# A change to a kernel

A Trainium2 kernel in raw Bass. Each change is traced through the code before it is run; then its result is given, and at the end why.

## The inputs

The reference program's inputs, by name, type and shape:

~~~text
L0_attn_a_x: float32 [4, 512, 512]
L0_attn_a_Wq: float32 [512, 512]
L0_attn_a_Wk: float32 [512, 128]
L0_attn_a_Wv: float32 [512, 128]
L0_attn_a_Wo: float32 [512, 512]
L0_attn_b_Wq: float32 [512, 512]
L0_attn_b_bq: float32 [512]
L0_attn_b_Wk: float32 [512, 512]
L0_attn_b_bk: float32 [512]
L0_attn_b_Wv: float32 [512, 512]
L0_attn_b_bv: float32 [512]
L0_attn_b_Wo: float32 [512, 512]
L0_attn_b_bo: float32 [512]
L0_ffn_gate_q: int32 [1376, 512]
L0_ffn_gate_scale: float32 [1376]
L0_ffn_gate_A: float32 [512, 32]
L0_ffn_gate_B: float32 [32, 1376]
L0_ffn_up_q: int32 [1376, 512]
L0_ffn_up_scale: float32 [1376]
L0_ffn_up_A: float32 [512, 32]
L0_ffn_up_B: float32 [32, 1376]
L0_ffn_down_q: int32 [512, 1376]
L0_ffn_down_scale: float32 [512]
L0_ffn_down_A: float32 [1376, 32]
L0_ffn_down_B: float32 [32, 512]
~~~

## The kernel

This version passes the check below. Parts that the changes do not touch are left out, as marked.

~~~python
from contextlib import ExitStack
import numpy as np
import concourse.bass as bass
from concourse import mybir
F32 = mybir.dt.float32
F32R = mybir.dt.float32r
BF16 = mybir.dt.bfloat16
F16 = mybir.dt.float16
I32 = mybir.dt.int32
ALU = mybir.AluOpType
ACT = mybir.ActivationFunctionType
AX_X = mybir.AxisListType.X
# ... lines 13 to 16 left out
HEADS, HD = 32, 16
# ... lines 18 to 31 left out
QUADS = HEADS // QUAD
MASKED = -1.0e30
PAIRS = HEADS // 2
class Signal:
    def __init__(self, sem, per_batch, credit=0):
        self.sem, self.per_batch, self.credit = sem, per_batch, credit
    def at(self, b, k):
        return b * self.per_batch + (k + self.credit)
class Phase:
# ... lines 41 to 47 left out
    def __exit__(self, *failed):
        if failed[0] is None:
# ... lines 50 to 55 left out
class Ring:
    def __init__(self, ctx, phase, nc, name, uses, slots, columns, slot_of=None, early=None):
        self.slots = slots
        self.psum = ctx.enter_context(nc.psum_tensor(f"{name}_ring", [P, slots, columns], F32))
        slot_of = slot_of or {u: i % slots for i, u in enumerate(uses)}
# ... lines 61 to 64 left out
        ahead = [0] * slots
        if early:
            s, n = self.place[early]
            ahead[s] = count[s] - n
        self.filled = [Signal(phase.semaphore(f"{name}_psum{s}_filled"), count[s], ahead[s])
                       for s in range(self.slots)]
        self.freed = [Signal(phase.semaphore(f"{name}_psum{s}_freed"), count[s], 1 + ahead[s])
# ... lines 72 to 108 left out
class Norm:
    def __init__(self, ctx, phase, nc, name, identf, x_dram):
        sb = lambda n, s, d: ctx.enter_context(nc.sbuf_tensor(f"{name}_{n}", s, d))
        sem = lambda n: phase.semaphore(f"{name}_{n}")
        self.ring = Ring(ctx, phase, nc, f"{name}_norm", [f"X{t}" for t in range(NT)], 2, D)
# ... lines 114 to 136 left out
    def statistics(self, dve, b, t):
        dve.wait_ge(self.loaded[t].sem, self.loaded[t].at(b, 16))
        dve.bn_stats(self.stats[:, t, :], self.x[:, t, :]).then_inc(self.stats_made.sem, 1)
        dve.wait_ge(self.stats_made.sem, self.stats_made.at(b, t + 1))
        dve.sem_inc(self.stats_seen, 1)
        dve.bn_aggr(self.mv[:, t, :], self.stats[:, t, :]).then_inc(self.aggregated.sem, 1)
        dve.wait_ge(self.aggregated.sem, self.aggregated.at(b, t + 1))
        dve.tensor_scalar(self.var[:, t:t + 1], self.mv[:, t, 1:2], EPS, None, ALU.add)\
           .then_inc(self.var_made.sem, 1)
    def root(self, pool, b, t):
        pool.wait_ge(self.var_made.sem, self.var_made.at(b, t + 1))
        pool.tensor_tensor(self.rstd[:, t:t + 1], self.var[:, t:t + 1], self.power[:], ALU.pow)\
            .then_inc(self.rstd_made.sem, 1)
    def normalise(self, dve, b, t):
        dve.wait_ge(self.rstd_made.sem, self.rstd_made.at(b, t + 1))
        if t >= 2:
            self.ring.read(dve, b, f"X{t - 2}")
        dve.tensor_scalar(self.xn[:, t % 2, :], self.x[:, t, :], self.mv[:, t, 0:1],
                          self.rstd[:, t:t + 1], ALU.subtract, ALU.mult).then_inc(self.normed.sem, 1)
    def transpose(self, pe, b, t):
        out = self.ring.take(pe, b, f"X{t}")
        pe.wait_ge(self.normed.sem, self.normed.at(b, t + 1))
        for f in range(KD):
            mm = pe.transpose(out[:, f * P:(f + 1) * P], self.xn[:, t % 2, f * P:(f + 1) * P],
                              self.identf[:])
        mm.then_inc(self.ring.is_filled(f"X{t}"), 1)
    def split_hi(self, act, b, t):
        src = self.ring.read(act, b, f"X{t}").rearrange("p (f t) -> p f t", f=KD)
        act.copy(self.xt[:, 0, :, t * P:(t + 1) * P], src).then_inc(self.hi_made.sem, 1)
    def split_lo(self, dve, b, t):
        src = self.ring.read(dve, b, f"X{t}").rearrange("p (f t) -> p f t", f=KD)
        dve.wait_ge(self.hi_made.sem, self.hi_made.at(b, t + 1))
        tok = slice(t * P, (t + 1) * P)
        dve.tensor_tensor(self.xt[:, 1, :, tok], src, self.xt[:, 0, :, tok].bitcast(F32), ALU.subtract)\
           .then_inc(self.ring.is_free(f"X{t}"), 1)
def passes(pe, out, pairs, start=True, stop=True):
    for i, (w, x) in enumerate(pairs):
        mm = pe.matmul(out, w, x, start=start and i == 0, stop=stop and i == len(pairs) - 1)
    return mm
class Timetable:
    SUB = 5
    def __init__(self, units, plan, head, n_parts):
        self.units, self.n_parts = units, n_parts
        self.cut = self.SUB * (PAIRS // units)
        end = self.SUB * PAIRS
        line = lambda b, lo, hi: [(b, j // self.SUB, j % self.SUB) for j in range(lo, hi)]
        self.plan = plan
        pure = max(head) + n_parts + 2
        self.head = ([None] * pure + line(0, 0, self.cut), dict(head))
        self.head[1].update({pure + j: [(k, bb, u, t) for k, bb, u, t in plan.get(j, []) if bb == 0]
                             for j in range(self.cut)})
        body = line(0, self.cut, end) + line(1, 0, self.cut)
        tasks = {}
        for pos, (b, s, i) in enumerate(body):
            tasks[pos] = [(k, b + bb, u, t) for k, bb, u, t in plan.get(s * self.SUB + i, [])]
        self.body = (body, tasks)
        n = end - self.cut
        last = {p: [x for x in tasks[p] if x[1] == 0] for p in range(n)}
        last[n + 1] = [("F", 0, 0, QUADS - 1)]
        last[n + 3] = [("C", 0, 0, KD - 1)]
        for t in range(NT):
            last[n + 5 + t] = [("O", 0, 0, t)]
        self.tail = (body[:n] + [None] * 10, last)
    def names(self, region):
        out = []
        for pos in range(len(region[0])):
            out += [(kind, u, t, 0) for kind, _, u, t in region[1].get(pos, []) if kind != "T"]
            out += [("T", u, t, p) for _, u, t, p in self.turned(region, pos)]
        return out
    def turned(self, region, pos, lag=0):
        return [(bb, u, t, p) for p in range(self.n_parts)
                for _, bb, u, t in self.started(region, pos, lag + p, "T")]
    @staticmethod
    def started(region, pos, lag, *kinds):
        return [x for x in region[1].get(pos - lag, []) if x[0] in kinds]
class Banks:
    def __init__(self, phase, name, psum, n, table):
# ... lines 214 to 216 left out
        before = [0] * n
        for key, region, times in (("head", table.head, 1), ("body", table.body, BATCH - 1),
                                   ("tail", table.tail, 1)):
            names = table.names(region)
            per = [len(range(i, len(names), n)) for i in range(n)]
            self.base[key] = (list(before), per)
            self.places[key] = {u: (i % n, i // n) for i, u in enumerate(names)}
            before = [x + times * p for x, p in zip(before, per)]
    def _at(self, where, use):
        key, b = where
        bank, nth = self.places[key][use]
        base, per = self.base[key]
        return bank, b * per[bank] + (base[bank] + nth)
# ... lines 230 to 240 left out
    def all_emptied(self, eng, where, uses, take=None):
        skip = None if take is None else self.places[where[0]][take][0]
# ... lines 243 to 250 left out
def attention(nc, phase, name, consts, x_dram, y_dram, w_dram, kv_heads, units, plan, head,
              rope_dram=None, bias_dram=None, biassel_dram=None):
    identf, identb, mask_qk = consts
    rope, biased = rope_dram is not None, bias_dram is not None
    rep = HEADS // kv_heads
    HU, KU = HEADS // units, kv_heads // units
    NQ, NKV = HU * HD, KU * HD
    NU = NQ + 2 * NKV
    OO = units * NU
    WN = OO + D
    NST = HU + KU
    TPARTS = -(-NST // 8)
    STEPS = PAIRS // units
    SUB = Timetable.SUB
    EW = 512
    QPU = QUADS // units
    XB = NT if rope else 2
    MAXIMA, TASKS = (3, 2) if rope else (2, 3)
    table = Timetable(units, plan, head, TPARTS)
    HI, LO = 0, 1
    SLOT_HI, SLOT_MID, Q_LO, K_LO = 2, 3, 5, 1
    with ExitStack() as ctx:
        sb = lambda n, s, d: ctx.enter_context(nc.sbuf_tensor(f"{name}_{n}", s, d))
        sem = lambda n: phase.semaphore(f"{name}_{n}")
        scores = ctx.enter_context(nc.psum_tensor(f"{name}_scores", [P, 2, EW], F32))
        maxima = ctx.enter_context(nc.psum_tensor(f"{name}_maxima", [P, MAXIMA, EW], F32))
        av = ctx.enter_context(nc.psum_tensor(f"{name}_av", [P, EW], F32))
        banks = Banks(phase, name, ctx.enter_context(nc.psum_tensor(f"{name}_tasks", [P, TASKS, 512], F32)),
                      TASKS, table)
# ... lines 280 to 299 left out
        region = sb("region", [P, 2 * 2 * SUB * EW], F32)
        probs = region[:].rearrange("p (q i n) -> p q i n", q=2, i=2 * SUB)
        wraw = region[:, 0:KD * WN].rearrange("p (f n) -> p f n", f=KD)
        if rope:
            trig = sb("trig", [P, NT, 2, HD], F32)
            turned = sb("turned", [P, 2, NQ + NKV], F32)
        if biased:
            biasraw, biashi = (region[:, KD * WN + i * D:KD * WN + (i + 1) * D] for i in range(2))
            selraw = region[:, KD * WN + 2 * D:KD * WN + 2 * D + (units + 1) * P + 1]
            bias = sb("bias", [P, D], F32R)
            sel = sb("sel", [P, units + 1, P], F32R)
# ... lines 311 to 315 left out
        UT = units * NT
# ... lines 317 to 335 left out
        cut_off = Signal(sem("cut_off"), SUB * PAIRS)
        nmax_chain = Signal(sem("nmax_chain"), 3 * PAIRS)
        nmax_split = Signal(sem("nmax_split"), PAIRS, 1)
        CHUNKS = SUB * PAIRS // 2
        scores_filled = [Signal(sem(f"scores{i}_filled"), CHUNKS) for i in range(2)]
        scores_freed = [Signal(sem(f"scores{i}_freed"), CHUNKS, 1) for i in range(2)]
        MB = 6 // MAXIMA
        maxima_filled = [Signal(sem(f"maxima{i}_filled"), MB * PAIRS) for i in range(MAXIMA)]
        maxima_freed = [Signal(sem(f"maxima{i}_freed"), MB * PAIRS, 1) for i in range(MAXIMA)]
        av_made = Signal(sem("av_made"), QUADS, 4)
        av_copied = Signal(sem("av_copied"), QUADS, 1)
        rows_filled = Signal(sem("rows_filled"), PAIRS, 1)
        rows_made = Signal(sem("rows_made"), PAIRS)
        rden_made = Signal(sem("rden_made"), QUADS)
        def head_at(kind):
            return [pos for pos, tasks in head.items() if any(x[0] == kind for x in tasks)]
        def split_cols(ap):
            return ap.rearrange("p (h d) -> p h d", d=HD)
        def unit(s):
            return s // STEPS
        def heads(s, i):
            h = 2 * (s % STEPS) + i
            return h, HU + h // rep, h // rep
        def stack_out(copy, eng, where, u, t, p):
            n = min(8, NST - 8 * p)
            src = banks.read(eng, where, ("T", u, t, p)).bitcast(BF16)[0:STK, 0:n * P]
            copy(stacks[0:STK, u % 2, 8 * p:8 * p + n, t * P:(t + 1) * P],
                 src.rearrange("p (h t) -> p h t", t=P)).then_inc(banks.is_free(where, ("T", u, t, p)), 1)
        if rope:
            MAXIMA_AT = ((2, (0,)), (2, (1,)), (2, (2,)), (2, (3,)), (2, (4, 5)))
        else:
            MAXIMA_AT = ((1, (4, 5)), (1, ()), (2, ()), (2, (0, 1)), (2, (2, 3)))
        FIRST_W = min(head_at("P"))
        OTHER_W = [max(head_at("P")) + 2 + 2 * f for f in range(KD)]
        FIRST = sum(len(ks) for ahead, ks in MAXIMA_AT if ahead == 2)
        TRANSPOSE_AT, ROWS_AT, VALUES_AT = 2, 3, 4
        def following(region, b, s, ahead):
            if s + ahead < PAIRS:
                return b, s + ahead
            return (b + 1, s + ahead - PAIRS) if region is table.body else None
        def preceding(region, b, s, back):
# ... lines 377 to 382 stand in the diff
            for b in range(BATCH - 1):
                part(table.body, ("body", b), b)
            part(table.tail, ("tail", 0), BATCH - 1)
        @block.sync
        def _(sp):
            for i in range(2):
                sp.sem_inc(stored[i].sem, 16)
            def load(b, t):
                sp.wait_ge(xhi_made.sem, xhi_made.at(b, t + 1 - XB))
                sp.dma_start(x[:, t % XB, :], x_dram[b, t]).then_inc(x_loaded[t].sem, 16)
            for t in range(XB):
                load(0, t)
            sp.dma_start(wraw[:, :, 0:NU], w_dram[:, :, 0:NU]).then_inc(first_w_loaded, 16)
            if rope:
                sp.dma_start(trig[:].rearrange("p t a d -> p (t a d)"), rope_dram).then_inc(extra_loaded, 16)
            if biased:
                sp.wait_ge(bias_cleared, 1)
                sp.dma_start(biasraw[0:2 * (units + 1), :], bias_dram).then_inc(extra_loaded, 16)
                sp.dma_start(selraw, biassel_dram).then_inc(extra_loaded, 16)
            def other_weights(fs):
                for f in fs:
                    sp.dma_start(wraw[:, f, NU:WN], w_dram[:, f, NU:WN]).then_inc(w_loaded[f], 16)
            other_weights((0, 1))
            for t in range(XB, NT):
                load(0, t)
            other_weights((2, 3))
            for t in range(NT - XB):
                load(1, t)
            def next_tokens(b, more):
# ... lines 412 to 436 left out
        def _(pool):
# ... lines 438 to 443 left out
                pool.wait_ge(maxima_freed[-1].sem, maxima_freed[-1].at(b, MB * (s + 1)))
                pool.wait_ge(rows_filled.sem, rows_filled.at(b, s - 1))
                pool.sem_inc(waited, 1)
                pool.tensor_copy(np_[:, :, :, 0], nm).then_inc(nmax_chain.sem, 1)
                pool.wait_ge(nmax_chain.sem, nmax_chain.at(b, 3 * s + 1))
                pool.tensor_tensor(nr, nm, np_[:, :, :, 0], ALU.subtract).then_inc(nmax_chain.sem, 1)
                pool.wait_ge(nmax_chain.sem, nmax_chain.at(b, 3 * s + 2))
                pool.sem_inc(waited, 1)
                pool.tensor_copy(np_[:, :, :, 1], nr).then_inc(nmax_chain.sem, 1)
                pool.wait_ge(nmax_chain.sem, nmax_chain.at(b, 3 * s + 3))
                pool.tensor_tensor(np_[:, :, :, 2], nr, np_[:, :, :, 1], ALU.subtract)\
                    .then_inc(nmax_split.sem, 1)
            def causal(b, s, i):
                sbk, nth = (SUB * s + i) % 2, (SUB * s + i) // 2
                chunk = probs[:, s // 2 % 2, SUB * (s % 2) + i, :]
                pool.wait_ge(scores_freed[sbk].sem, scores_freed[sbk].at(b, nth + 1))
                pool.sem_inc(waited, 1)
                for at in ((0,), (0,), (0, 384), (0, 384), (0, 256))[i]:
                    last = pool.affine_select(out=chunk[:, at:at + P], in_=chunk[:, at:at + P],
                                              compare_op=ALU.is_ge, fill=0.0, base=0, pattern=[[1, P]],
                                              channel_multiplier=-1)
                last.then_inc(cut_off.sem, 1)
            def replicate(b, u, t):
                k = u * NT + t
                st = staged[:, t]
                hi, mid = st[:, :, SLOT_HI:SLOT_HI + 1, :], st[:, :, SLOT_MID, :]
                pool.tensor_copy(st[:, 0:HU, 0:2, :], hi[:, 0:HU].broadcast_to([P, HU, 2, HD]))
                pool.tensor_copy(st[:, 0:HU, 4, :], mid[:, 0:HU])
                pool.tensor_copy(st[:, HU:NST, 4:6, :], hi[:, HU:NST].broadcast_to([P, KU, 2, HD]))
# ... lines 473 to 479 stand in the diff
                    for _, bb, u, t in table.started(region, pos, 3 if rope else 2, "P"):
                        k = u * NT + t
                        r = rest[:, k % 2, :]
                        pool.wait_ge(mid_made.sem, mid_made.at(b0 + bb, k + 1))
                        pool.tensor_tensor(staged[:, t, 0:HU, Q_LO, :], split_cols(r[:, 0:NQ]),
                                           staged[:, t, 0:HU, SLOT_MID, :], ALU.subtract)
                        pool.tensor_tensor(staged[:, t, HU:NST, K_LO, :], split_cols(r[:, NQ:NQ + NKV]),
                                           staged[:, t, HU:NST, SLOT_MID, :], ALU.subtract)\
                            .then_inc(low_made.sem, 1)
                        replicate(b0 + bb, u, t)
                    if step is not None:
                        bs, s, i = step
                        ahead, ks = MAXIMA_AT[i]
                        after = following(region, b0 + bs, s, ahead)
                        if 5 in ks and after is not None:
                            split_max(*after)
                        causal(b0 + bs, s, i)
                    elif region is table.head and region[0][pos + 1] is not None:
                        split_max(0, 0)
                        if FIRST == 6:
                            split_max(0, 1)
            whole(pool, part)
        @block.scalar
        def _(act):
            for sems in (banks.freed, [f.sem for f in scores_freed + maxima_freed]):
                for one in sems:
                    act.sem_inc(one, 1)
            act.sem_inc(av_made.sem, 4)
            act.sem_inc(av_copied.sem, 1)
# ... lines 509 to 512 left out
            def first_weights():
                act.wait_ge(first_w_loaded, 16)
                act.copy(w[:, HI, :, 0:NU], wraw[:, :, 0:NU]).then_inc(w_hi_made, 1)
                if biased:
                    act.wait_ge(extra_loaded, 32)
                    act.copy(biashi.bitcast(F32R), biasraw)
                    act.copy(sel[:].rearrange("p a n -> p (a n)"), selraw[:, 0:(units + 1) * P])\
# ... lines 520 to 523 left out
            def copy_context(b, n):
                act.wait_ge(av_made.sem, av_made.at(b, n + 1))
                act.wait_ge(rden_made.sem, rden_made.at(b, n))
                act.copy(avs[:], av[:]).then_inc(av_copied.sem, 1)
            def part(region, where, b0):
                for pos, step in enumerate(region[0]):
                    if region is table.head:
                        if pos == FIRST_W:
                            first_weights()
                        if pos in OTHER_W:
                            other_weights(OTHER_W.index(pos))
                        if pos == OTHER_W[-1] + 1:
                            if biased:
                                act.wait_ge(extra_made, 1)
                            act.wait_ge(w_lo_made, 1 + KD)
                    if step is not None:
                        bs, s, i = step
                        if i == 0 and s % 2 == 1 and (before := preceding(region, b0 + bs, s, 3)) is not None:
                            copy_context(before[0], before[1] // 2)
                    elif region is table.tail and region[0][pos - 1] is not None:
                        copy_context(b0, QUADS - 1)
                    for _, u, t, p in table.turned(region, pos, 1):
                        if p >= 1:
                            stack_out(act.copy, act, where, u, t, p)
                    for kind, bb, _, t in table.started(region, pos, 1, "X", "C"):
                        src = banks.read(act, where, (kind, 0, t, 0))
                        if kind == "X":
                            act.copy(xt[:, HI, :, t * P:(t + 1) * P], src.rearrange("p (f t) -> p f t", f=KD))\
                               .then_inc(xhi_made.sem, 1)
                        else:
                            act.copy(ct[:, HI, t, :], src).then_inc(chi_made.sem, 1)
                    for _, bb, u, t in table.started(region, pos, 1, "P"):
                        psum = banks.read(act, where, ("P", u, t, 0))
                        if not rope:
                            act.copy(staged[:, t, :, SLOT_HI, :], split_cols(psum[:, 0:NQ + NKV]))\
                               .then_inc(qk_hi.sem, 1)
# ... lines 560 to 565 stand in the diff
                            act.wait_ge(roped.sem, roped.at(b0 + bb, k + 1))
                            act.copy(staged[:, t, :, SLOT_HI, :], split_cols(rest[:, k % 2, 0:NQ + NKV]))\
                               .then_inc(qk_hi.sem, 1)
                    for _, bb, u, t in table.started(region, pos, 3 if rope else 2, "P"):
                        k = u * NT + t
                        if rope:
                            act.wait_ge(qk_rest.sem, qk_rest.at(b0 + bb, k + 1))
                        else:
# ... lines 574 to 588 stand in the diff
            dve.memset(power[:], -0.5)
            dve.memset(av[:], 0.0).then_inc(av_cleared, 1)
            if biased:
                dve.memset(biasraw, 0.0).then_inc(bias_cleared, 1)
            def first_weights():
                dve.wait_ge(w_hi_made, 1)
                dve.tensor_tensor(w[:, LO, :, 0:NU], wraw[:, :, 0:NU], w[:, HI, :, 0:NU].bitcast(F32),
                                  ALU.subtract).then_inc(w_lo_made, 1)
                if biased:
                    dve.wait_ge(extra_hi, 1)
                    dve.scalar_tensor_tensor(out=bias[:], in0=biashi, scalar=selraw[:, (units + 1) * P:],
                                             in1=biasraw, op0=ALU.mult, op1=ALU.add).then_inc(extra_made, 1)
                if rope:
                    dve.wait_ge(extra_loaded, 16)
            def other_weights(f):
                dve.wait_ge(w_hi_made, 2 + f)
                dve.tensor_tensor(w[:, LO, f, NU:WN], wraw[:, f, NU:WN], w[:, HI, f, NU:WN].bitcast(F32),
                                  ALU.subtract).then_inc(w_lo_made, 1)
            def statistics(b, t):
                dve.wait_ge(x_loaded[t].sem, x_loaded[t].at(b, 16))
                dve.bn_stats(stats[:, t, :], x[:, t % XB, :]).then_inc(stats_made.sem, 1)
                dve.wait_ge(stats_made.sem, stats_made.at(b, t + 1))
                dve.sem_inc(stats_seen, 1)
                dve.bn_aggr(mv[:, t, :], stats[:, t, :]).then_inc(aggregated.sem, 1)
                dve.wait_ge(aggregated.sem, aggregated.at(b, t + 1))
                dve.tensor_scalar(var[:, t:t + 1], mv[:, t, 1:2], EPS, None, ALU.add)\
                   .then_inc(var_made.sem, 1)
            def normalise(b, t):
                dve.wait_ge(rstd_made.sem, rstd_made.at(b, t + 1))
                dve.tensor_scalar(x[:, t % XB, :], x[:, t % XB, :], mv[:, t, 0:1], rstd[:, t:t + 1],
                                  ALU.subtract, ALU.mult).then_inc(normed.sem, 1)
# ... lines 620 to 637 left out
            def remainder(where, b, u, t):
                k = u * NT + t
                dst = rest[:, k % 2, 0:NQ + NKV]
                if rope:
# ... lines 642 to 645 left out
                dve.wait_ge(qk_hi.sem, qk_hi.at(b, k + 1))
                dve.tensor_tensor(split_cols(dst), split_cols(src), staged[:, t, :, SLOT_HI, :], ALU.subtract)\
                   .then_inc(qk_rest.sem if rope else banks.is_free(where, ("P", u, t, 0)), 1)
            def reduce_max(b, s, k):
                mb, nth = k % MAXIMA, MB * s + k // MAXIMA
                dve.wait_ge(maxima_filled[mb].sem, maxima_filled[mb].at(b, nth + 1))
                if k == 0:
                    dve.wait_ge(nmax_split.sem, nmax_split.at(b, s - 1))
                nm, h, src = nmax[:, s % 2], k % 2, maxima[:, mb, :]
                if k < 2:
                    dve.tensor_reduce(nm[:, 0, h:h + 1], src[:, 0:P], AX_X, ALU.max, negate=True)
                    last = dve.tensor_reduce(nm[:, 1, h:h + 1], src[:, P:3 * P], AX_X, ALU.max, negate=True)
                else:
                    qt = 1 + k // 2
                    last = dve.tensor_reduce(nm[:, qt, h:h + 1], src[:, 0:(qt + 1) * P], AX_X, ALU.max,
                                             negate=True)
                last.then_inc(maxima_freed[mb].sem, 1)
            def max_rows(b, s):
                dve.wait_ge(rows_filled.sem, rows_filled.at(b, s + 1))
                src = av[MAXROW:MAXROW + 3, :].bitcast(BF16)
                h, _, _ = heads(s, 0)
                dve.tensor_copy(stacks[MAXROW:MAXROW + 3, unit(s) % 2, h:h + 2, :],
                                src.rearrange("p (h t) -> p h t", t=T)).then_inc(rows_made.sem, 1)
            def finish(where, b, n):
                src = banks.read(dve, where, ("F", 0, n, 0)).rearrange("p (g c) -> p g c", c=QROWS)
                dve.reciprocal(rden[:, n % 2, :], src[:, :, HD]).then_inc(rden_made.sem, 1)
                dve.wait_ge(rden_made.sem, rden_made.at(b, n + 1))
                at = n % 2 * QUAD * HD
                dst = cx[:, n // 2 % 2, :, at:at + QUAD * HD].rearrange("p t (h d) -> p t h d", d=HD)
# ... lines 675 to 680 stand in the diff
                        if pos == FIRST_W:
                            first_weights()
                        if pos in OTHER_W:
                            other_weights(OTHER_W.index(pos))
                    if step is not None:
                        bs, s, i = step
# ... lines 687 to 705 stand in the diff
                            src = src.rearrange("p (f t) -> p f t", f=KD)
                            dve.wait_ge(xhi_made.sem, xhi_made.at(b0 + bb, t + 1))
                            lo, hi = xt[:, LO, :, tok], xt[:, HI, :, tok]
                        else:
                            dve.wait_ge(chi_made.sem, chi_made.at(b0 + bb, t + 1))
                            lo, hi = ct[:, LO, t, :], ct[:, HI, t, :]
                        dve.tensor_tensor(lo, src, hi.bitcast(F32), ALU.subtract)\
                           .then_inc(banks.is_free(where, (kind, 0, t, 0)), 1)
                    for _, bb, _, t in table.started(region, pos, 1, "O"):
                        y = banks.read(dve, where, ("O", 0, t, 0))
                        dve.wait_ge(res_loaded[t % 2].sem, res_loaded[t % 2].at(b0 + bb, 16 * (t // 2 + 1)))
                        dve.tensor_tensor(res[:, t % 2, :], y, res[:, t % 2, :], ALU.add)\
                           .then_inc(banks.is_free(where, ("O", 0, t, 0)), 1)
                    for _, bb, u, t in table.started(region, pos, 1, "P"):
                        dve.wait_ge(v_hi.sem, v_hi.at(b0 + bb, u * NT + t + 1))
                        if rope:
                            rotate(where, b0 + bb, u, t)
# ... lines 723 to 728 stand in the diff
                        if region is table.head and region[0][pos + 1] is not None:
                            for k in range(6):
                                reduce_max(0, 0, k)
                            max_rows(0, 0)
                            for k in range(FIRST):
                                reduce_max(0, 1, k)
            whole(dve, part)
        @block.tensor
        def _(pe):
            THREE = ((HI, HI), (LO, HI), (HI, LO))
            pe.wait_ge(ones_set, 2)
            pe.wait_ge(av_cleared, 1)
            def project(out, src, t, c0, n, bias_row):
                tok = slice(t * P, (t + 1) * P)
                pairs = [(src[:, a, f, tok], w[:, c, f, c0:c0 + n]) for f in range(KD) for a, c in THREE]
                if biased:
                    pairs.append((sel[:, bias_row, :], bias[:, 0:n]))
                return passes(pe, out, pairs)
            def block_scores(out, lhs, rhs, mask, diag):
                pe.matmul(out, lhs, rhs, start=True, stop=False, skip_group_check=True)
                return pe.matmul(out[:, diag:diag + P], identb[:], mask[:], start=False, stop=True,
                                 skip_group_check=True)
            def max_scores(b, s, k):
                mb, nth = k % MAXIMA, MB * s + k // MAXIMA
                pe.wait_ge(maxima_freed[mb].sem, maxima_freed[mb].at(b, nth))
                st, (h, hk, _) = stacks[:, unit(s) % 2], heads(s, k % 2)
                for qt in ((0, 1) if k < 2 else (1 + k // 2,)):
                    n, at = (qt + 1) * P, P if qt == 1 else 0
                    mm = block_scores(maxima[:, mb, at:at + n], st[0:STK, h, qt * P:(qt + 1) * P],
# ... lines 758 to 768 left out
            def exp_scores(b, s, i):
                sbk, nth = (SUB * s + i) % 2, (SUB * s + i) // 2
                pe.wait_ge(scores_freed[sbk].sem, scores_freed[sbk].at(b, nth))
# ... lines 772 to 774 left out
                for kb, hh, at in (((0, 0, 0),), ((0, 1, 0),), ((1, 0, 0), (3, 0, 384)),
# ... lines 776 to 778 left out
                    mm = pe.matmul(scores[:, sbk, at:at + n], st[:, hk, kb * P:(kb + 1) * P], st[:, h, kb * P:T],
                                   start=True, stop=True)
                mm.then_inc(scores_filled[sbk].sem, 1)
            def values(b, n, rows_out):
                if rows_out:
                    pe.wait_ge(rows_made.sem, rows_made.at(b, 2 * n + 4))
                pe.wait_ge(cut_off.sem, cut_off.at(b, 2 * SUB * (n + 1)))
                pe.wait_ge(av_copied.sem, av_copied.at(b, n))
                for kb in range(NT):
                    for j in range(QUAD):
                        s, i = 2 * n + j // 2, j % 2
                        chunk, at = ((i, 0), (2 + i, 0), (4, 256 * i), (2 + i, 384))[kb]
                        mm = pe.matmul(av[j * QROWS:j * QROWS + VW, kb * P:T], v[:, unit(s) % 2, kb, heads(s, i)[2], :],
                                       probs[:, n % 2, SUB * (s % 2) + chunk, at:at + T - kb * P],
                                       start=kb == 0, stop=kb == NT - 1)
                mm.then_inc(av_made.sem, 1)
# ... lines 795 to 799 left out
            def transposes(where, b, kind, t):
                out = banks.take(pe, where, (kind, 0, t, 0))
                if kind == "X":
# ... lines 803 to 805 left out
                for i in range(NT):
                    src = x[:, t % XB, i * P:(i + 1) * P] if kind == "X" else cx[:, t % 2, i, :]
                    mm = pe.transpose(out[:, i * P:(i + 1) * P], src, identf[:])
                mm.then_inc(banks.is_filled(where, (kind, 0, t, 0)), 1)
            def part(region, where, b0):
                for pos, step in enumerate(region[0]):
                    if step is not None:
                        bs, s, i = step
                        b = b0 + bs
                        exp_scores(b, s, i)
                        if i == TRANSPOSE_AT and (after := following(region, b, s, 1)) is not None:
                            max_transposes(*after)
                        ahead, ks = MAXIMA_AT[i]
                        if (after := following(region, b, s, ahead)) is not None:
                            if 0 in ks and after[1] % STEPS == 0:
                                banks.all_emptied(pe, where, [("T", unit(after[1]), t, p)
                                                              for t in range(NT) for p in range(TPARTS)])
                            for k in ks:
                                max_scores(*after, k)
                        if i == VALUES_AT and s % 2 == 0 and (before := preceding(region, b, s, 1)) is not None:
                            values(before[0], before[1] // 2, following(region, b, s, 1) is not None)
                    for _, bb, _, n in table.started(region, pos, 0, "F"):
                        pe.wait_ge(av_copied.sem, av_copied.at(b0 + bb, n + 1))
                        context(where, n)
                    for kind, bb, u, t in table.started(region, pos, 0, "X", "C", "P", "O"):
                        bt = b0 + bb
                        if kind in "XC":
                            transposes(where, bt, kind, t)
                        elif kind == "P":
                            out = banks.take(pe, where, ("P", u, t, 0))
                            if u == 0:
                                if region is table.head and t == 0:
# ... lines 838 to 840 left out
                                banks.all_emptied(pe, where, [("X", 0, t, 0)], take=("P", u, t, 0))
                            elif region is table.head and t == 0:
# ... lines 843 to 845 left out
                        else:
                            out = banks.take(pe, where, ("O", 0, t, 0))
                            banks.all_emptied(pe, where, [("C", 0, KD - 1, 0)], take=("O", 0, t, 0))
                            project(out, ct, t, OO, D, units)\
                                .then_inc(banks.is_filled(where, ("O", 0, t, 0)), 1)
                    for bb, u, t, p in table.turned(region, pos):
                        if p == 0:
                            k = u * NT + t
                            pe.wait_ge(replicated.sem, replicated.at(b0 + bb, k + 1))
                            pe.wait_ge(low_made.sem, low_made.at(b0 + bb, k + 1))
# ... lines 856 to 860 left out
                    if step is None:
                        if region is table.head and region[0][pos + 1] is not None:
# ... lines 863 to 869 left out
                        if region is table.tail and region[0][pos - 1] is not None:
                            values(b0, QUADS - 1, False)
            whole(pe, part)
def ffn(nc, phase, name, consts, x_dram, y_dram, gate_dram, up_dram, down_dram, scales_dram, dscale_dram, xa_dram,
# ... lines 874 to 876 left out
    slots = {u: i % 3 for i, u in enumerate(uses)}
# ... lines 878 to 881 left out
    with ExitStack() as ctx:
        sb = lambda n, s, d: ctx.enter_context(nc.sbuf_tensor(f"{name}_{n}", s, d))
        sem = lambda n: phase.semaphore(f"{name}_{n}")
# ... lines 885 to 947 left out
        def _(sp):
# ... lines 949 to 973 left out
            def batch(b, ahead, first=False):
                if ahead and not first:
# ... lines 976 to 990 left out
        def _(pool):
            for t in range(NT):
                norm.root(pool, 0, t)
            def batch(b, ahead):
                for n in range(NI):
# ... lines 996 to 999 left out
                    if ahead and STATS_AT <= n < STATS_AT + NT:
# ... lines 1001 to 1005 left out
        def _(act):
# ... lines 1007 to 1033 left out
            def batch(b, ahead):
                def scale(n, j):
# ... lines 1036 to 1039 left out
                    act.activation(scaled[0:r, j, :], src, ACT.Identity, scale=scales[0:r, j, n:n + 1])\
# ... lines 1041 to 1049 left out
                for n in range(NI + 1):
                    if n < NI:
                        scale(n, 0)
                        scale(n, 1)
# ... lines 1054 to 1056 left out
                if ahead:
                    norm.split_hi(act, b + 1, 0)
                    norm.split_hi(act, b + 1, 1)
                if ahead:
# ... lines 1061 to 1063 left out
                if ahead:
# ... lines 1065 to 1069 left out
        def _(dve):
            norm.setup(dve)
            for t in range(NT + 1):
                if t < NT:
                    norm.statistics(dve, 0, t)
                if t >= 1:
                    norm.normalise(dve, 0, t - 1)
# ... lines 1077 to 1122 left out
            def batch(b, ahead, first=False):
# ... lines 1124 to 1140 left out
                for n in range(NI + 1):
# ... lines 1142 to 1148 left out
                    if ahead and STATS_AT <= n < STATS_AT + NT:
                        norm.statistics(dve, b + 1, n - STATS_AT)
                    if ahead and NORMALISE_AT <= n < NORMALISE_AT + 2:
                        norm.normalise(dve, b + 1, n - NORMALISE_AT)
                if ahead:
                    for t in (0, 1):
                        norm.split_lo(dve, b + 1, t)
                        norm.normalise(dve, b + 1, t + 2)
                if ahead:
# ... lines 1158 to 1161 left out
                if ahead:
# ... lines 1163 to 1183 left out
        def _(pe):
# ... lines 1185 to 1187 left out
            def first_factor(b):
                out = ring.take(pe, b, "A")
                for t in (2, 3):
                    norm.ring.emptied(pe, b + 1, f"X{t}")
# ... lines 1192 to 1195 left out
            def batch(b, ahead, first=False):
# ... lines 1197 to 1212 left out
                def down(out, t, ks):
                    tok = slice(t * P, (t + 1) * P)
                    for n in ks:
# ... lines 1216 to 1223 left out
                if ahead:
# ... lines 1225 to 1230 left out
                if ahead:
# ... lines 1232 to 1240 left out
                if ahead:
# ... lines 1242 to 1252 left out
            with pe.Fori(1, BATCH - 1) as b:
                batch(b, True)
            batch(BATCH - 1, False)
def program(nc, d):
    with ExitStack() as ctx:
        mid = [nc.dram_tensor(f"mid{i}", (BATCH, NT, P, D), F32, kind="Internal").ap() for i in range(3)]
        consts = constants(ctx, nc)
        feed = [d[n] for n in ("gate_q", "up_q", "down_q", "scales", "dscale", "xa", "gb", "ub", "da", "db")]
        with Phase(nc) as phase:
            attention(nc, phase, "aa", consts, d["x"], mid[0], d["wa"], KV_GQA, UNITS_A, PLAN_A, HEAD_A,
                      rope_dram=d["trig"])
        with Phase(nc) as phase:
            ffn(nc, phase, "f1", consts, mid[0], mid[1], *feed)
        with Phase(nc) as phase:
            attention(nc, phase, "ab", consts, mid[1], mid[2], d["wb"], HEADS, UNITS_B, PLAN_B, HEAD_B,
                      bias_dram=d["bias"], biassel_dram=d["biassel"])
        with Phase(nc) as phase:
            ffn(nc, phase, "f2", consts, mid[2], d["y"], *feed)
def timed(*tasks):
    plan = {}
    for j, kind, bb, u, t in tasks:
        plan.setdefault(j, []).append((kind, bb, u, t))
    return plan
UNITS_A, UNITS_B = 2, 4
BATCH_SLOTS = Timetable.SUB * PAIRS
def late(first, step, kind):
    every = [first + step * i for i in range(BATCH_SLOTS // step)]
    return [(j % BATCH_SLOTS, kind, -(j // BATCH_SLOTS), 0, i) for i, j in enumerate(every)]
CONTEXT = [*late(16, 10, "F"), *late(33, 20, "C")]
PLAN_A = timed(
# ... lines 1283 to 1289 stand in the diff
PLAN_B = timed(
    *[(20 * (u - 1) + j, "P", 0, u, t) for u in range(1, 4) for t, j in enumerate((4, 5, 6, 7))],
    *CONTEXT,
    *[(20 * (u - 1) + j, "T", 0, u, t) for u in range(1, 4) for t, j in enumerate((8, 9, 10, 11))],
    *[(j, "O", -1, 0, t) for t, j in enumerate((14, 15, 16, 17))],
    *[(j, "X", 1, 0, t) for t, j in enumerate((53, 54, 59, 60))],
    *[(60 + j, "P", 1, 0, t) for t, j in enumerate((4, 5, 6, 7))],
    *[(60 + j, "T", 1, 0, t) for t, j in enumerate((8, 9, 10, 11))],
)
HEAD_A = timed(
    *[(3 + t, "X", 0, 0, t) for t in range(NT)],
    *[(7 + 2 * t, "P", 0, 0, t) for t in range(NT)],
    *[(14 + 2 * t, "T", 0, 0, t) for t in range(NT)],
)
HEAD_B = timed(
    *[(j, "X", 0, 0, t) for t, j in enumerate((3, 4, 8, 9))],
    *[(11 + 2 * t, "P", 0, 0, t) for t in range(NT)],
    *[(18 + 2 * t, "T", 0, 0, t) for t in range(NT)],
)
def kernel(**inputs):
    import concourse.bacc as bacc
    from concourse.bass_utils import run_bass_kernel_spmd
    a = {k.removeprefix("L0_"): np.asarray(v) for k, v in inputs.items()}
    def by_feature(w):
        n = -(-w.shape[0] // P)
        w = np.pad(w, ((0, n * P - w.shape[0]), (0, 0)))
        return np.ascontiguousarray(w.reshape(n, P, -1).transpose(1, 0, 2))
    inv = (1.0 / np.float32(ROPE_BASE) ** (np.arange(0, HD, 2, dtype=np.float32) / np.float32(HD)))
    freqs = np.arange(T, dtype=np.float32)[:, None] * inv.astype(np.float32)[None]
    cos, sin = np.cos(freqs).astype(np.float32), np.sin(freqs).astype(np.float32)
# ... lines 1320 to 1326 left out
    def by_unit(q, k, v, units):
        parts = [np.split(m, units, axis=-1) for m in (q, k, v)]
        return [m[u] for u in range(units) for m in parts]
# ... lines 1330 to 1354 left out
    for key, v in arrays.items():
        v = np.ascontiguousarray(v)
        feed[f"in_{key}"] = v
        d[key] = nc.dram_tensor(f"in_{key}", v.shape, mybir.dt.from_np(v.dtype), kind="ExternalInput").ap()
# ... lines 1359 to 1362 left out
~~~

## The check

Each version is built for the chip and then run in the instruction-level simulator with its race detector on. The run must end, and the outputs must be finite and agree with the reference within bounds. A version can fail by a data race, a semaphore race, a deadlock, NaN or inf, wrong values, a read of memory that it has not written, or a refusal by the build. The simulator fills memory that was never written with NaN and refuses most reads of bytes that still belong to an earlier tile.

## Change 1, to the kernel above

~~~diff
--- before.py
+++ after.py
@@ -377,6 +377,8 @@
             if s >= back:
                 return b, s - back
             return (b - 1, s - back + PAIRS) if region is table.body else None
+        def x_ahead(region):
+            return (5, 4, 2) if rope and region is not table.head else (3, 2, 1)
         block = ctx.enter_context(nc.Block())
         def whole(eng, part):
             part(table.head, ("head", 0), 0)
@@ -473,7 +475,7 @@
                 pool.tensor_copy(st[:, HU:NST, 0, :], mid[:, HU:NST]).then_inc(replicated.sem, 1)
             def part(region, where, b0):
                 for pos, step in enumerate(region[0]):
-                    for _, bb, _, t in table.started(region, pos + 2, 0, "X"):
+                    for _, bb, _, t in table.started(region, pos + x_ahead(region)[1], 0, "X"):
                         pool.wait_ge(var_made.sem, var_made.at(b0 + bb, t + 1))
                         pool.tensor_tensor(rstd[:, t:t + 1], var[:, t:t + 1], power[:], ALU.pow)\
                             .then_inc(rstd_made.sem, 1)
@@ -560,6 +562,15 @@
                         act.wait_ge(av_made.sem, av_made.at(b0 + bb, QPU * (u - 1)))
                         act.copy(v[:, u % 2, t, :, 0:HD], split_cols(psum[:, NQ + NKV:NU]))\
                            .then_inc(v_hi.sem, 1)
+                    if step is not None:
+                        bs, s, i = step
+                        b = b0 + bs
+                        sbk, nth = (SUB * s + i) % 2, (SUB * s + i) // 2
+                        if i == 0 and s % 2 == 0:
+                            act.wait_ge(av_made.sem, av_made.at(b, s // 2 - 1))
+                        act.wait_ge(scores_filled[sbk].sem, scores_filled[sbk].at(b, nth + 1))
+                        act.activation(probs[:, s // 2 % 2, SUB * (s % 2) + i, :], scores[:, sbk, :], ACT.Exp,
+                                       scale=0.25).then_inc(scores_freed[sbk].sem, 1)
                     if rope:
                         for _, bb, u, t in table.started(region, pos, 2, "P"):
                             k = u * NT + t
@@ -574,15 +585,6 @@
                             banks.emptied(act, where, ("P", u, t, 0))
                         act.copy(staged[:, t, :, SLOT_MID, :], split_cols(rest[:, k % 2, 0:NQ + NKV]))\
                            .then_inc(mid_made.sem, 1)
-                    if step is not None:
-                        bs, s, i = step
-                        b = b0 + bs
-                        sbk, nth = (SUB * s + i) % 2, (SUB * s + i) // 2
-                        if i == 0 and s % 2 == 0:
-                            act.wait_ge(av_made.sem, av_made.at(b, s // 2 - 1))
-                        act.wait_ge(scores_filled[sbk].sem, scores_filled[sbk].at(b, nth + 1))
-                        act.activation(probs[:, s // 2 % 2, SUB * (s % 2) + i, :], scores[:, sbk, :], ACT.Exp,
-                                       scale=0.25).then_inc(scores_freed[sbk].sem, 1)
             whole(act, part)
         @block.vector
         def _(dve):
@@ -675,6 +677,17 @@
                 rd = rden[:, n % 2, :].rearrange("p (t h) -> p t h", h=QUAD).unsqueeze(3).broadcast_to([P, NT, QUAD, HD])
                 dve.tensor_tensor(dst, src[:, :, 0:HD].rearrange("p (t h) d -> p t h d", h=QUAD), rd, ALU.mult)\
                    .then_inc(banks.is_free(where, ("F", 0, n, 0)), 1)
+            def maxima_of(region, b, s, i):
+                ahead, ks = MAXIMA_AT[i]
+                if (after := following(region, b, s, ahead)) is not None:
+                    for k in ks:
+                        reduce_max(*after, k)
+            def tokens_of(region, pos, b0):
+                stats_ahead, _, norm_ahead = x_ahead(region)
+                for _, bb, _, t in table.started(region, pos + stats_ahead, 0, "X"):
+                    statistics(b0 + bb, t)
+                for _, bb, _, t in table.started(region, pos + norm_ahead, 0, "X"):
+                    normalise(b0 + bb, t)
             def part(region, where, b0):
                 for pos, step in enumerate(region[0]):
                     if region is table.head:
@@ -687,19 +700,15 @@
                         b = b0 + bs
                         if i == ROWS_AT and (after := following(region, b, s, 1)) is not None:
                             max_rows(*after)
-                        ahead, ks = MAXIMA_AT[i]
-                        if (after := following(region, b, s, ahead)) is not None:
-                            for k in ks:
-                                reduce_max(*after, k)
+                        if not rope:
+                            maxima_of(region, b, s, i)
                     for _, bb, _, n in table.started(region, pos, 1, "F"):
                         finish(where, b0 + bb, n)
                     for _, u, t, p in table.turned(region, pos, 1):
                         if p == 0:
                             stack_out(dve.tensor_copy, dve, where, u, t, p)
-                    for _, bb, _, t in table.started(region, pos + 3, 0, "X"):
-                        statistics(b0 + bb, t)
-                    for _, bb, _, t in table.started(region, pos + 1, 0, "X"):
-                        normalise(b0 + bb, t)
+                    if not rope:
+                        tokens_of(region, pos, b0)
                     for kind, bb, _, t in table.started(region, pos, 1, "X", "C"):
                         src, tok = banks.read(dve, where, (kind, 0, t, 0)), slice(t * P, (t + 1) * P)
                         if kind == "X":
@@ -723,6 +732,9 @@
                         else:
                             remainder(where, b0 + bb, u, t)
                     if rope:
+                        if step is not None:
+                            maxima_of(region, b, s, i)
+                        tokens_of(region, pos, b0)
                         for _, bb, u, t in table.started(region, pos, 2, "P"):
                             remainder(where, b0 + bb, u, t)
                     if step is None:
@@ -1283,7 +1295,7 @@
     *[(j, "P", 0, 1, t) for t, j in enumerate((4, 10, 15, 20))], *CONTEXT,
     *[(j, "T", 0, 1, t) for t, j in enumerate((11, 17, 22, 27))],
     *[(j, "O", -1, 0, t) for t, j in enumerate((14, 19, 24, 29))],
-    *[(j, "X", 1, 0, t) for t, j in enumerate((43, 44, 45, 46))],
+    *[(j, "X", 1, 0, t) for t, j in enumerate((34, 37, 40, 43))],
     *[(j, "P", 1, 0, t) for t, j in enumerate((48, 52, 57, 60))],
     *[(j, "T", 1, 0, t) for t, j in enumerate((54, 58, 62, 66))],
 )
~~~

### Trace

1. The diff by hunk:
 - `x_ahead(region)` is new: (5, 4, 2) for rope outside the head, else (3, 2, 1).
 - Pool: the `rstd` root uses lookahead `x_ahead(region)[1]` instead of 2; touches `var_made`, `rstd_made`.
 - ACT: the Exp block (`scores`, `probs`, `scores_filled`, `scores_freed`, `av_made`) moves ahead of the rope `qk_hi` copy and the `mid_made` copy.
 - DVE: `maxima_of` and `tokens_of` wrap the maxima reductions and `statistics`/`normalise`.
 - DVE: both run early without rope, and after `rotate` with rope (`maxima`, `nmax`, `x`, `mv`, `rstd`).
 - PLAN_A: the "X" tasks with bb=1 move from 43, 44, 45, 46 to 34, 37, 40, 43.

2. `x_ahead` for attention "ab": `rope` is false, so it returns (3, 2, 1), the old constants. For "aa" the head also keeps (3, 2, 1). HEAD_A places X at 3..6, so statistics run from position 0, roots from 1, normalise from 2. That closes for the head's own tokens.

3. Exp move on ACT. Can Exp now block the `roped` consumer in a cycle? At one position ACT copies `v` (`v_hi`), runs Exp after `scores_filled`, then waits `roped`. DVE waits `v_hi`, rotates, runs `maxima_of`, then `remainder`, which waits `qk_hi`. PE issues `exp_scores` first at each step, waiting on `scores_freed` from earlier chunks. Exp needs no `qk_hi` from its own position. `probs` reuse keeps `act.wait_ge(av_made.sem, av_made.at(b, s // 2 - 1))`, moved along with the activation. No wait was lost, and Exp's operands (PSUM in, SBUF out) are as before.

4. DVE move: `b`, `s`, `i` are set under `if step is not None`, and the moved `maxima_of` has the same guard. The wait on `nmax_split` at k == 0 and the wait on `maxima_filled` are both inside `reduce_max`. Nothing is dropped; rotate merely precedes it.

5. The timetable in numbers. HEADS = 32 gives PAIRS = 16. For "aa", units = 2, `self.cut = self.SUB * (PAIRS // units)` = 5*8 = 40, and `end` = 80. The body is `line(0, self.cut, end) + line(1, 0, self.cut)`: positions 0..39 hold slots 40..79 of batch b0, positions 40..79 hold slots 0..39 of batch b0+1.

6. Old X entries: slots 43..46 fall in the first line at positions 3..6, with `b + bb` = 0 + 1. The old statistics lookahead of 3 puts the first at position 0, exactly the body's start. Every later batch's tokens then had statistics, root, normalise and transpose inside the body.

7. New X entries: which line receives each?
 - t=2, slot 40: position 0, batch b0+1.
 - t=3, slot 43: position 3, batch b0+1.
 - t=0, slot 34: 34 < 40, so it is in the second line at position 74, with `b + bb` = 1 + 1 = 2.
 - t=1, slot 37: position 77, also batch b0+2.

8. Could the head cover the missing slots 34 and 37 for batch 1? The head includes slots 0..39, but filters with `for k, bb, u, t in plan.get(j, []) if bb == 0`. These entries have bb = 1, so they are dropped. Batch 1's X0 and X1 are issued nowhere before the first body trip.

9. Lookahead in the body, first trip, b0 = 0. Each trip scans `for pos, step in enumerate(region[0])` from pos 0, and `started` looks at `region[1].get(pos - lag, [])`.
 - Statistics fire where pos + 5 is an X position. For X at 0 and 3 that would be pos -5 and -2: never. For 74 and 77 it is pos 69 and 72.
 - Roots fire at pos + 4: for 0 and 3, pos -4 and -1: never. For 74 and 77, pos 70 and 73.
 - Normalise fires at pos + 2: for X at 0, never. For X at 3, pos 1: `normalise(1, 3)`.

10. Does the head perform these for the boundary? `tokens_of(region, pos, b0)` with the head region reads only `region[1]` of the head, which carries no bb=1 task. Its last positions produce no batch 1 statistics or roots. The body entry comes directly after `part(table.head, ("head", 0), 0)`.

11. Values at DVE body position 1. `normalise(1, 3)` begins with `dve.wait_ge(rstd_made.sem, rstd_made.at(b, t + 1))`. The head produced four `rstd_made` increments, one per tile of batch 0. The Signal definition is in left out lines; four tiles per batch and the old waits imply per_batch 4, so the wait asks four more increments beyond batch 0's total. Any credit shifts both batches alike.

12. Can Pool supply them? Its next roots in this trip come at positions 70 and 73, for batch 2, and first wait `var_made.at(2, 1)`, which stands five above what batch 0 left. `var_made` comes from DVE statistics at positions 69 and 72, behind the blocked wait on DVE's own queue. Pool cannot pass, and DVE cannot reach those statistics. The cycle has no exit.

13. PE side: at body position 0 it takes `("X", 0, 2, 0)` for batch 1 and transposes `x`. Its wait is in left out lines, so it is not relied on. If that wait names normalised tile 2 of batch 1, PE stops at position 0 already, and DVE would stall at position 1 on `maxima_filled`. If it does not, DVE still stops at `normalise(1, 3)`. Both branches end in a stall; the second would also have PE reading unnormalised `x`.

14. Could wrong values or an out-of-bounds batch appear first? In the last body trip the X entries at 74 and 77 would name batch BATCH, and P of batch 1 at slot 48 would read stale `xt` for tile 0. Both lie later than the stall in the first trip. Construction of names and places raises no key problem visible here: each (kind, u, t) still occurs once in the body.

15. Weighing: the reordered ACT and DVE blocks keep their waits. The plan move crosses the cut at 40, and the lookahead of 5 crosses the region's start even for tiles 2 and 3. The missing `rstd_made` increments hold on every schedule. A possible race from a hidden PE wait depends on unseen lines and ranks below. The forecast is a hang in the first attention, in its first body trip.

Verdict before the run: it deadlocks (chance of passing: 3 in 100).

### Result

The version deadlocked.

~~~text
DeadlockException: Deadlock detected!
simulate(): machine quiescent with 33 timeline(s) still parked — deadlock:
  core 0 I-109: parked on SemWait { wait: SyncWait { sync_type: semaphore, id: 104, ant_name: Some("aa_task_bank1_freed"), wait_mode: sem_ge_imm, wait_value: Some(37), wait_reg: None }, receive_overhead_ns: 0 }
  core 0 I-2513: parked on SemWait { wait: SyncWait { sync_type: semaphore, id: 101, ant_name: Some("aa_task_bank0_filled"), wait_mode: sem_ge_imm, wait_value: Some(21), wait_reg: None }, receive_overhead_ns: 8 }
  core 0 I-3857: parked on SemWait { wait: SyncWait { sync_type: semaphore, id: 101, ant_name: Some("aa_task_bank0_filled"), wait_mode: sem_ge_imm, wait_value: Some(21), wait_reg: None }, receive_overhead_ns: 11 }
  core 0 I-514: parked on SemWait { wait: SyncWait { sync_type: semaphore, id: 148, ant_name: Some("aa_scores1_freed"), wait_mode: sem_ge_imm, wait_value: Some(22), wait_reg: None }, receive_overhead_ns: 8 }
  core 0 I-6240: parked on SemWait { wait: SyncWait { sync_type: semaphore, id: 131, ant_name: Some("aa_normed"), wait_mode: sem_ge_imm, wait_value: Some(7), wait_reg: None }, receive_overhead_ns: 29 }
[cut]
~~~

## Trying a fix

Steps 7 to 9 found it: PE's `aa_normed` wait for 7 is batch 1, tile 2 (4 + 3), which nothing normalises. The list is cut. In `PLAN_A`, every X slot must stay at or above cut 40 plus lookahead 5.

~~~diff
--- before.py
+++ after.py
@@ -1296,5 +1296,5 @@
     *[(j, "T", 0, 1, t) for t, j in enumerate((11, 17, 22, 27))],
     *[(j, "O", -1, 0, t) for t, j in enumerate((14, 19, 24, 29))],
-    *[(j, "X", 1, 0, t) for t, j in enumerate((34, 37, 40, 43))],
+    *[(j, "X", 1, 0, t) for t, j in enumerate((45, 47, 50, 51))],
     *[(j, "P", 1, 0, t) for t, j in enumerate((48, 52, 57, 60))],
     *[(j, "T", 1, 0, t) for t, j in enumerate((54, 58, 62, 66))],
~~~

Body positions 5, 7, 10 and 11 put statistics at 0, 2, 5 and 6, roots one position later and normalisation at 3, 5, 8 and 9, all in the same trip. Each X precedes its P at 48, 52, 57 or 60 and shares no position with another task. The two task banks rotate differently, and the moved Exp and maxima may expose a race that rests on left-out waits of `rotate`. That risk looks smaller than the evidence for the repair. Chance of passing: 83 in 100.

The patched version passed the check.

The pass confirms that X slots 45, 47, 50 and 51 end the hang; the patched version was not run on a chip. The patch cures the fault. It gives up the early start: every X slot is later than before the change, and the four span 6 slots, not the 9 of change 1. The limit of 45 holds only for this cut and lookahead. Smaller values in `x_ahead` would lower it, but never below the cut of 40, so with this cut slots 34 and 37 had to move. The `rotate` risk was a guess at left-out lines.

## Why change 1 failed

A task's lookahead work is issued only in its own region and trip: `started` reads `region[1].get(pos - lag, [])`, and a trip begins at position 0. So the task's position in its region minus the largest lookahead must not be negative, and the slot must lie on the side of the cut that gives the intended batch. In the body the position is slot minus cut for a slot at or above the cut, and slot minus cut plus `end` for a slot below it. Before the change, X slot 43 less cut 40 and lookahead 3 gave exactly 0. By the code, batch 1's tile 2 is never normalised and the other increments stand behind the blocked waits, so a chip would hang too (not run); the Trainium skill's page "Debugging Trainium Hangs" names unsatisfiable waits as a cause.

The trace in hindsight. The forecast was right, and steps 7 to 10 decide it. The place where DVE stops is false. Step 13 says "DVE would stall at position 1 on `maxima_filled`", and step 12's "blocked wait" puts the stop at `normalise(1, 3)`. Step 13's other branch also names `normalise(1, 3)`, but only if PE does not wait, and PE does. In the rope path `banks.read` for X at lag 1 precedes both `maxima_of` and `tokens_of`, and the message shows `aa_task_bank0_filled` >= 21. Step 4's "rotate merely precedes it" is incomplete: the reads for F, T, X, C and O now precede the maxima as well. Step 12 also holds Pool at position 70's root; it parks earlier, in `causal` at position 1. Steps 11 and 13 leaned on left-out lines. The wait on `aa_normed` settles step 13, and it shows four per batch for `normed`, which supports step 11's figure for `rstd_made` without showing that semaphore. Step 14's batch BATCH fault is absent from the patched version, whose X slots in `PLAN_A` all exceed the cut of 40.

To carry over. When tasks move in a timetable cut into head and repeated body, or a lookahead grows, compute each task's position in its region minus the largest lookahead. It must not fall below 0, and each slot must stay on the side of the cut that gives the intended batch.
